# A change to a kernel

A Trainium2 kernel in raw Bass. Each change is traced through the code before it is run; then its result is given, and at the end why.

## The inputs

From the reference program:

~~~python
kernel_name = 'mk_gnn_ffn_d1_gnn_r8_8d9202'
~~~

The reference program's inputs, by name, type and shape:

~~~text
x: float32 [6250, 256]
src: int32 [206250]
dst: int32 [206250]
L0_gnn_W: float32 [256, 256]
L0_gnn_b: float32 [256]
L0_gnn_prelu_a: float32 [256]
L0_ffn_Wr: float32 [256, 8]
L0_ffn_br: float32 [8]
L0_ffn_W1: float32 [8, 256, 512]
L0_ffn_b1: float32 [8, 512]
L0_ffn_W2: float32 [8, 512, 256]
L0_ffn_b2: float32 [8, 256]
L0_ffn_gamma: float32 [256]
L0_ffn_beta: float32 [256]
~~~

## The kernel

This version passes the check below. Parts that the changes do not touch are left out, as marked.

~~~python
import itertools
from contextlib import ExitStack
import concourse.bass as bass
from concourse import mybir
ALU = mybir.AluOpType
ACT = mybir.ActivationFunctionType
AXX = mybir.AxisListType.X
F32 = mybir.dt.float32
F32R = mybir.dt.float32r
BF16 = mybir.dt.bfloat16
I32 = mybir.dt.int32
U32 = mybir.dt.uint32
ds = bass.ds
P = 128
# ... lines 15 to 17 left out
GN = 8
GROUPS = P // GN
CPG = 3
# ... lines 21 to 23 left out
STEPS = 4
SG = GROUPS // STEPS
SC = SG * CPG
PAIR = 2
HALF = 64
BOTH = HALF + ROWS
# ... lines 30 to 35 left out
GCH = 35
# ... lines 37 to 43 left out
def gnn_ffn_kernel(nc, a, out, E):
    x, src, dst, pairs = a["x"], a["src"], a["dst"], a["pairs"]
    N, D = out.shape
    NX, _, F = a["W1"].shape
    T = -(-N // P)
    REST = N - (T - 1) * P
    KD, KF = D // P, F // P
    COLS = edge_columns(E)
    EDGES = P * COLS
# ... lines 53 to 58 left out
    WIN_AT = [sum(hi - lo for lo, hi in WIN[:j]) * SG for j in range(CPG + 1)]
    HSTEPS = COLS // SC
    SEG = COLS // SEGS
    POS_BITS = SEG.bit_length()
    RSTEPS = SEGS * USED // SC
    NRANGE = COLS // RANGE
    BATCH = P * U
    MAXB = -(-EDGES // BATCH) + 1
    BIG = float(EDGES)
    CAP = float(-(-N * CAPACITY_FACTOR // NX))
    GT = 3
    NG = (T - 1) // GT
    HELD, FIRST, SQUARED, FIX_FROM, EARLY = 24, 12, 22, 22, 16
    FIX_ENDS = [min(HELD, max(0, t + 1 - FIX_FROM)) for t in range(T)]
    ROOT_AT, KEY_AT = 13, 7
    SPLIT = HELD + 3
    HOT_AT, COUNT_AT = SPLIT + 1, SPLIT + 6
# ... lines 76 to 82 stand in the diff
    GATHERED = sorted(d for first in GFIRST for d in range(first, T - 3, GCYCLE))
    FROM = 2
    DENSE = [d for d in range(T) if d not in GATHERED]
    ND, NGATH, ITEMS = len(DENSE), len(GATHERED), GCH + 1
    NP = (ND + 1) // 2
    def even_runs(cols):
        at = 0
        while at < len(cols):
            n = 1
            while at + n < len(cols) and cols[at + n] - cols[at + n - 1] == cols[min(at + 1, len(cols) - 1)] - cols[at]:
                n += 1
            yield at, n, cols[at], cols[at + 1] - cols[at] if n > 1 else 1
            at += n
    def picks(cols, every):
        for r in range(every):
            for at, n, col, step in even_runs(cols[r::every]):
                first = r + at * every
# ... lines 100 to 105 left out
    LAST = (ND - 1) % 2
    assert DENSE[ND - 3:] == [T - 3, T - 2, T - 1] and NGATH % len(GFIRST) == 0 and ROWS <= HALF
    def items(i, s):
        lo = FROM
        for m, d in enumerate(GATHERED):
            hi = DENSE.index(d + 1) + 1
            q, n = (i - lo) * STEPS + s, (hi - lo) * STEPS - 1
# ... lines 113 to 117 left out
        m, lo, hi = items(i, s)
        return [m * GCH + j for j in range(lo, hi) if j < GCH]
    def followers(i, s):
        return [n + RING for n in chunks(i, s) if n + RING < NGATH * GCH] if i < ND else []
    assert T % 4 == 1 and T == NG * GT + 1 and NG % 2 == 0
    assert T * P << POS_BITS < 1 << 24 and COLS % SEGS == 0 and SEG <= 256 and SEGS * USED % SC == 0
    assert HSTEPS % 2 == 0 and STEPS % 2 == 0 and KEYS <= 512 and MID <= 256
# ... lines 125 to 127 left out
    with ExitStack() as ctx:
        def sb(name, shape, dt=F32):
            return ctx.enter_context(nc.sbuf_tensor(name, shape, dt))
        def sem(name):
            return ctx.enter_context(nc.semaphore(name))
# ... lines 133 to 140 left out
        dinv = sb("dinv", [P, T])
        eps = sb("eps", [P, 1])
        neg_half = sb("neg_half", [P, 1])
        bias_bc = sb("bias_bc", [P, D])
# ... lines 145 to 171 left out
        hot_win = [[hot_key[:, k, WIN_AT[j]:WIN_AT[j + 1]].rearrange("p (b n c) -> p b n c", b=SG // PAIR, c=PAIR) for j in range(CPG)] for k in range(2)]
# ... lines 173 to 188 left out
        agg = sb("agg", [P, D])
        neg = sb("neg", [P, D])
# ... lines 191 to 198 left out
        TAB_AT = ADJ_AT + 2 * P * T * WORD
        REGION_END = TAB_AT + T * 2 * D * WORD
        W1_AT = ADJ_AT - EARLY_W1 * KD * F * WORD
        assert (NX - EARLY_W1) * KD * F <= P * T and LAST == 1
# ... lines 203 to 205 left out
        def tenants(at, end=REGION_END):
            place_at = [at]
# ... lines 208 to 221 left out
        W = room("W", [P, KD, D + 1])
        below = room("below", [P, NCUT, 2 * HALF])
        before = room("before", [T, NCUT, T])
# ... lines 225 to 240 left out
        tab = tenants(TAB_AT)("tab", [P, T, 2 * D], F32R)
        room = tenants(ADJ_AT)
        adj = [room(f"adj{k}", [P, P * T], F32R) for k in range(2)]
# ... lines 244 to 262 left out
        high = room("high", [P, COLS], BF16)
# ... lines 264 to 299 left out
        bank_pairs = [ctx.enter_context(nc.psum_tensor(f"banks{i}", [P, 2, 512], F32)) for i in range(4)]
        banks = [bank_pairs[i // 2][:, i % 2, :] for i in range(8)]
        h_ps, turn_ps, deg = banks[0:2], banks[2:4], banks[4]
        cum_ps, off_ps, flag_ps = banks[5], banks[6], banks[7]
        adj_ps, acc, zsum, rt_ps = banks[0:SG], banks[4:6], banks[6], banks[7]
        first_ps = banks[4:7]
        acc_row = banks[6]
        edge_ps = banks[7][:, 0:2 * BOTH]
        lim_ps = banks[0:2]
        table_ps = [banks[2][0:1, 128 * k:128 * k + T] for k in range(3)]
        zt_ps, h1_ps, y_ps = banks[0:2], banks[2:6], banks[6:8]
# ... lines 311 to 354 left out
        lo_made = sem("lo_made")
        h_kept = sem("h_kept")
        list_in = [sem(f"list_in{k}") for k in range(2)]
        own_dst_made = sem("own_dst_made")
        hot_row_made = sem("hot_row_made")
        row_in = [sem(f"row_in{u}") for u in range(RING)]
        row_used = sem("row_used")
        tile_by_sp = [sem(f"tile_by_sp{k}") for k in range(2)]
        x1_by_sp = [sem(f"x1_by_sp{k}") for k in range(2)]
        raw_in = [sem(f"raw_in{k}") for k in range(2)]
        raw_free = sem("raw_free")
        decoded = sem("decoded")
        edges_turned = sem("edges_turned")
        turned_kept = sem("turned_kept")
        hot_ready = sem("hot_ready")
        bank_ready = sem("bank_ready")
# ... lines 371 to 376 stand in the diff
        tile_in = [sem(f"tile_in{k}") for k in range(2)]
        x1_stored = [sem(f"x1_stored{k}") for k in range(2)]
        x1_out = sem("x1_out")
        zacc_clear = sem("zacc_clear")
        zsum_done = sem("zsum_done")
        g_dst_in = sem("g_dst_in")
        g_consts = sem("g_consts")
        g_pro = sem("g_pro")
        h_stored = sem("h_stored")
        lim_turned = sem("lim_turned")
        table_made = sem("table_made")
        table_ready = sem("table_ready")
        src_in = [sem(f"src_in{h}") for h in range(len(PARTS))]
        dst_in = sem("dst_in")
        dst_free = sem("dst_free")
        rows_in = [sem(f"rows_in{u}") for u in range(U)]
# ... lines 393 to 442 left out
        def sums_free(eng, d):
            eng.wait_ge(epi, d * EPI + (2 * EPI + 2))
        def tile(buf, t):
            return buf[:, ds(t, 1), :].rearrange("p o d -> p (o d)")
        def high_part(t):
            return tab[:, t, 0:D]
        def low_part(t):
            return tab[:, t, D:2 * D]
# ... lines 451 to 461 left out
        def block_edges(eng, d):
            return (eng.value_load(table[0:1, 0, ds(d, 1)], min_val=0, max_val=EDGES),
                    eng.value_load(table[0:1, 1, ds(d, 1)], min_val=1, max_val=MAXB),
                    eng.value_load(table[0:1, 2, ds(d, 1)], min_val=0, max_val=MAXB * T))
        def x1_group(g, n):
            return x1_dram[ds(g * (GT * P), n * P), :].rearrange("(t p) d -> p t d", p=P)
# ... lines 468 to 470 left out
        def first_layer(e, cols):
            return W1a[:, ds(e, 1), :, cols].rearrange("p o k f -> p (o k) f")
        def load_W2(eng, k):
            eng.wait_ge(rt, ROUTE_IX)
            e = chosen(eng, k)
            eng.dma_start(b2e[:, k, :], a["b2"][ds(e, 1), :].to_broadcast([P, D])).then_inc(b2_in[k], 16)
            eng.dma_start(W2e[:, k, :, :], a["W2"][ds(e, 1), :, :].rearrange("e (k p) d -> p (e k) d", p=P)).then_inc(w2_in[k], 16)
        @block.sync
        def _(sp):
            sp.sem_inc(res_free, 2)
            sp.dma_start(dst_all[:, 0:COLS], dst[0:EDGES].rearrange("(p c) -> p c", p=P)).then_inc(edges_in, 16)
            with nc.allow_non_contiguous_dma(reason="the edge after each partition's last, once"):
# ... lines 483 to 488 left out
            for buf, name in ((bias_bc, "b"), (slope_bc, "prelu_a")):
# ... lines 490 to 494 left out
            def load_list(m):
                at = sp.value_load(list_starts[0:1, m:m + 1], min_val=0, max_val=2 * EDGES)
                sp.dma_start(lists[:, m % 2, :, :], pairs.rearrange("e s -> (e s)")[ds(at, 2 * P * GCH)].rearrange("(p c s) -> p c s", c=GCH, s=2)).then_inc(list_in[m % 2], 16)
            with sp.If(is_dense(sp)):
                for d in range(2):
                    sp.dma_start(xin[:, d, :], x[d * P:(d + 1) * P, :]).then_inc(tile_by_sp[d], 16)
                for lo, hi in TABLE_PARTS:
# ... lines 502 to 505 left out
                    sp.dma_start(h_table[lo * P:hi * P, :].rearrange("(t p) d -> p t d", p=P), tab[:, lo:hi, :].bitcast(F32)).then_inc(h_kept, 16)
# ... lines 507 to 510 left out
                for d in range(T):
                    sp.wait_ge(epi, d * EPI + (2 * EPI + 5))
# ... lines 513 to 526 left out
            with sp.Else():
# ... lines 528 to 530 left out
                sp.dma_start(h_table.rearrange("(t p) d -> p t d", p=P), tab[:, :, :].bitcast(F32)).then_inc(h_stored, 16)
                sp.wait_ge(table_ready, 1)
                with sp.Fori(0, T) as d:
                    start, n, first = block_edges(sp, d)
                    with sp.Fori(0, n) as j:
                        b = first + j
                        at = nc.s_assert_within(start + j * BATCH, 0, EDGES, skip_runtime_bounds_check_because="a block's last batch starts before its last edge")
                        def edges(t, lo, hi):
                            return t[ds(at, BATCH)].rearrange("(p u) -> p u", u=U)[:, lo:hi]
# ... lines 540 to 546 left out
            def store(t, kk, n):
                sp.wait_ge(done, t * 2 + (2 * GT * 2 + 2))
                sp.dma_start(out[ds(t * P, n), :], res[0:n, kk, :]).then_inc(res_stored[kk], 16)
# ... lines 550 to 564 left out
        def _(pool):
# ... lines 566 to 597 left out
            def load_tile(d, k):
                g.dma_start(xin[:, k, :], x[ds(d * P, P), :]).then_inc(tile_in[k], 16)
# ... lines 600 to 602 left out
            def store_x1(d, k):
                hold(pool, epi, d * EPI + (2 * EPI + 5))
                g.dma_start(x1_dram[ds(d * P, P), :], x1[:, k, :]).then_inc(x1_stored[k], 16)
# ... lines 606 to 614 left out
            with pool.If(is_dense(pool)):
# ... lines 616 to 636 left out
                def ends(i):
                    for n in followers(i, STEPS - 1):
                        gather(n)
                    if i % 2 and i + 5 < ND:
                        load_edges((i + 5) // 2)
                    for s in range(STEPS - 1):
# ... lines 643 to 650 left out
                for i in range(ND):
# ... lines 652 to 658 left out
                pool.wait_ge(acc_ready, T - 1)
                load_W1(EARLY_W1, NX)
            with pool.Else():
# ... lines 662 to 683 left out
                pool.wait_ge(acc_ready, T)
# ... lines 685 to 687 left out
            def power(t):
                hold(pool, norm, t * NORM + 3 * NORM)
                g.tensor_tensor(rstdf[:, ds(t, 1)], vare[:, ds(t, 1)], neg_half[:, :], ALU.pow).then_inc(pow_ready, 1)
# ... lines 691 to 711 left out
        def _(dve):
# ... lines 713 to 720 left out
            dve.sem_inc(epi, 2 * EPI)
# ... lines 722 to 741 left out
            step(v.scalar_tensor_tensor(out=mark[1][:, :], in0=dst_all[:, 0:COLS], scalar=float(1 << POS_BITS), in1=position[:, :],
                                        op0=ALU.mult, op1=ALU.add))
            dve.wait_ge(w_mean, 1)
            for k in range(KD):
                v.scalar_tensor_tensor(out=W[:, k, 1:D + 1], in0=cum_ps[:, 0:D], scalar=-1.0 / D, in1=W[:, k, 1:D + 1],
                                       op0=ALU.mult, op1=ALU.add).then_inc(w_centred, 1)
            dve.wait_ge(rise_made, 1)
            settled()
            step(v.scalar_tensor_tensor(out=mark[0][:, :], in0=rise[:, :], scalar=0.0, in1=mark[1][:, :], op0=ALU.is_gt, op1=ALU.mult))
# ... lines 751 to 757 left out
            v.tensor_scalar(over_run[:, :], runs[:, :, USED], 0.0, None, ALU.is_gt, ALU.add, accum_out=overfull[:, :]).then_inc(found, 1)
# ... lines 759 to 780 left out
            with dve.If(by_runs(dve)):
                for c in range(RSTEPS):
# ... lines 783 to 791 left out
                    v.tensor_tensor(hot_run[k], hot_run[k], by_pair(2), ALU.mult).then_inc(ones_ready, 1)
                    if c:
                        x_stats(dve_tiles[c - 1:c])
            with dve.Else():
                pro[0] = among
                x_stats(dve_tiles[0:RSTEPS - 1])
                def degree_step(c, k):
                    dve.wait_ge(counted, c + 1)
                    one_hot(hot_src[:, k, :, :], iota_src[:, :, :], low7[:, ds(c * SC, SC)]).then_inc(ones_ready, 1)
                    one_hot(hot_blk[k], iota_src[:, 0:T, :], high[:, ds(c * SC, SC)]).then_inc(ones_ready, 1)
# ... lines 802 to 805 left out
                v.tensor_copy(high[:, :], high_i[:, :]).then_inc(gen_hist, 1)
# ... lines 807 to 810 left out
            at = RSTEPS - 1
# ... lines 812 to 814 left out
            x_stats(dve_tiles[at:at + 2])
            settled()
            step(v.tensor_scalar(row_key[:, :], row_g[:, :], float(-KEYS), float(-MID), ALU.mult, ALU.add))
# ... lines 818 to 822 left out
            v.tensor_scalar(deg_loop[:, :], deg_sb[:, :], 1.0, None, ALU.add).then_inc(deg_kept, 1)
            def root_of(lo, hi):
                v.scalar_tensor_tensor(out=scale[:, lo:hi], in0=xmv[:, lo:hi, 1], scalar=LN_EPS, in1=deg_loop[:, lo:hi],
                                       op0=ALU.add, op1=ALU.mult).then_inc(root_in, 1)
# ... lines 827 to 829 left out
            x_stats(dve_tiles[at + 2:at + 3])
# ... lines 831 to 833 left out
            v.scalar_tensor_tensor(out=first_key[:, :], in0=block_key[:, :], scalar=float(P * T), in1=row_key[:, :].to_broadcast([BOTH, NP]),
                                   op0=ALU.mult, op1=ALU.add).then_inc(decoded, 1)
            x_stats(dve_tiles[at + 3:at + 7])
# ... lines 837 to 839 left out
            step(v.scalar_tensor_tensor(out=later[:, 0, :], in0=cut[:, 0, :], scalar=float(P), in1=cut[:, 2, :], op0=ALU.add, op1=ALU.min))
# ... lines 841 to 845 left out
            step(v.scalar_tensor_tensor(out=later[:, 1, :], in0=later[:, 0, :], scalar=float(P), in1=cut[:, 4, :], op0=ALU.add, op1=ALU.min))
# ... lines 847 to 850 left out
            v.tensor_scalar(width[:, :, :], width[:, :, :], float(P), None, ALU.is_gt, ALU.add, accum_out=lost[:, :]).then_inc(lost_made, 1)
            v.tensor_scalar(wide_block[:, :], wide_block[:, :], float(P * GCH), None, ALU.is_gt, ALU.add, accum_out=over_wide[:, :]).then_inc(lost_made, 1)
            step(v.tensor_scalar(pick[:, 0, :], cut[:, 0, :], row_is[:, 0:1], None, ALU.mult))
            settled()
            step(v.scalar_tensor_tensor(out=pick[:, 1, :], in0=later[:, 0, :], scalar=row_is[:, 1:2], in1=pick[:, 0, :], op0=ALU.mult, op1=ALU.add))
            settled()
            step(v.scalar_tensor_tensor(out=pick[:, 0, :], in0=later[:, 1, :], scalar=row_is[:, 2:3], in1=pick[:, 1, :], op0=ALU.mult, op1=ALU.add))
            settled()
            for lo, hi, cols in HALVES:
                for slots, blocks in cols:
                    v.tensor_scalar(starts[lo:hi, slots], pick[lo:hi, 0, blocks], 2.0, None, ALU.mult).then_inc(starts_ready, 1)
            for slots, blocks in LISTED:
                v.tensor_scalar(list_starts[:, slots], pick[0:1, 0, blocks], 2.0, None, ALU.mult).then_inc(starts_ready, 1)
            dve.wait_ge(root_made, 2)
            v.reciprocal(dinv[:, :], sd[:, :]).then_inc(scale_ready, 1)
            v.reciprocal(scale[:, 0:FIRST], sd1[:, 0:FIRST]).then_inc(scale_ready, 1)
            x_stats(dve_tiles[at + 7:at + 9])
            dve.wait_ge(flag_made, 1)
            v.tensor_copy(flag[:, :], flag_ps[0:1, 0:1]).then_inc(flag_ready, 1)
            x_stats(dve_tiles[at + 9:])
# ... lines 871 to 879 left out
            def low_of(t):
                dve.wait_ge(hi_made, t - HELD + 1)
                v.scalar_tensor_tensor(out=low_part(t), in0=h_ps[t % 2][:, 1:D + 1], scalar=scale[:, t:t + 1],
                                       in1=high_part(t).bitcast(F32), op0=ALU.mult, op1=ALU.subtract).then_inc(lo_made, 1)
            def fix_low(t):
                dve.wait_ge(hi_fixed, t + 1)
                v.scalar_tensor_tensor(out=low_part(t), in0=unscaled(t), scalar=scale[:, t:t + 1],
                                       in1=high_part(t).bitcast(F32), op0=ALU.mult, op1=ALU.subtract).then_inc(lo_fixed, 1)
            def last_tiles(between):
                lows = FIX_ENDS[HELD - 3]
                for t in range(lows):
                    fix_low(t)
                for t in range(HELD, T):
                    low_of(t)
                    if t in between:
                        between[t]()
                    for u in range(FIX_ENDS[t - 3], FIX_ENDS[t - 2]):
                        fix_low(u)
# ... lines 898 to 911 stand in the diff
                dve.wait_ge(epi, e + 3)
                v.scalar_tensor_tensor(out=agg[:, :], in0=agg[:, :], scalar=0.0, in1=neg[:, :], op0=ALU.max, op1=ALU.add).then_inc(epi, 1)
            def x1_stats(d, k, alone):
                e = d * EPI + 2 * EPI
                dve.wait_ge(epi, e + 4)
                if alone:
                    dve.wait_ge(tile_in[k], d * 16 + 16)
                    dve.wait_ge(x1_out, d + 2)
                else:
                    landed, value = tile_landed(d)
                    dve.wait_ge(landed, value)
                    if d >= 2:
                        landed, value = x1_landed(d - 2)
                        dve.wait_ge(landed, value)
                v.tensor_tensor(x1[:, k, :], xin[:, k, :], agg[:, :], ALU.add).then_inc(epi, 1)
                hold(dve, epi, e + 5)
                v.bn_stats(stats[:, :], x1[:, k, :]).then_inc(epi, 1)
                hold(dve, epi, e + 6)
                v.bn_aggr(mvb[:, :], stats[:, :]).then_inc(epi, 1)
            dve.wait_ge(zacc_clear, 1)
            def x1_norm(d, k, n=P):
                hold(dve, sd2_made, d * 2 + 2)
                v.reciprocal(rstd[:, ds(d, 1)], sd[:, 0:1]).then_inc(epi, 1)
                hold(dve, epi, d * EPI + 3 * EPI)
                dve.wait_ge(zsum_done, d + 2)
                v.scalar_tensor_tensor(out=zacc[0:n, :], in0=x1[0:n, k, :], scalar=rstd[0:n, ds(d, 1)], in1=zacc[0:n, :],
                                       op0=ALU.mult, op1=ALU.add).then_inc(zsum_done, 1)
            def shifts(lo, hi, means):
                dve.wait_ge(epi, (hi + 2) * EPI)
                v.scalar_tensor_tensor(out=shift[:, lo:hi], in0=means, scalar=-1.0, in1=rstd[:, lo:hi], op0=ALU.mult, op1=ALU.mult).then_inc(shift_ready, 1)
            def shift_total():
                dve.wait_ge(shift_ready, 1)
                v.tensor_reduce(shift_sum[:, :], shift[:, 0:T - 1], AXX, ALU.add).then_inc(shift_ready, 1)
            with dve.If(is_dense(dve)):
                def decode(q):
# ... lines 947 to 952 left out
                    v.scalar_tensor_tensor(out=place_row[:, :], in0=blk_i[:, :], scalar=float(-P), in1=source, op0=ALU.mult, op1=ALU.add).then_inc(decoded, 1)
                    v.scalar_tensor_tensor(out=wide[:, :], in0=target, scalar=float(T), in1=blk_i[:, :], op0=ALU.mult, op1=ALU.add).then_inc(decoded, 1)
                    dve.wait_ge(decoded, q * 4 + 4)
                    dve.sem_inc(raw_free, 1)
                    v.tensor_scalar(key_row[:, :], wide[:, :], first_key[:, q:q + 1], float(MID), ALU.add, ALU.min).then_inc(decoded, 1)
                def add_loop(i):
                    dve.wait_ge(bank_kept, i * (STEPS * SG) + (STEPS * SG + SG))
                    own = adj[i % 2][:, DENSE[i] * P:(DENSE[i] + 1) * P]
                    v.tensor_tensor(own, own.bitcast(F32), ident[:, :], ALU.add).then_inc(loop_added, 1)
                def rows_turned(b, v_):
                    at = b % 2 * HALF
                    return turned[:, b // 2 % 2, v_, at:at + ROWS]
                def source_rows(b, s):
# ... lines 966 to 968 left out
                    dve.wait_ge(bank_ready, b * (STEPS * SG) + (s + 1) * SG)
                    v.tensor_tensor(hot_src[:, kk, :, :].rearrange("p n (j c) -> p n j c", j=CPG), iota_src[:, :, :].rearrange("p n (j c) -> p n j c", j=CPG),
                                    rows_turned(b, 0).rearrange("p (o j g) -> p o j g", o=1, j=CPG)[:, :, :, s * SG:(s + 1) * SG].to_broadcast([P, P, CPG, SG]),
                                    ALU.is_equal).then_inc(hot_ready, 1)
                def key_rows(b, s, j):
                    lo, hi = WIN[j]
                    at = j * GROUPS + s * SG
                    shape = [P, SG // PAIR, hi - lo, PAIR]
                    v.tensor_tensor(hot_win[s % 2][j], iota_key[:, lo:hi, :].rearrange("p (o n) c -> p o n c", o=1).to_broadcast(shape),
                                    rows_turned(b, 1)[:, at:at + SG].rearrange("p (b o c) -> p b o c", o=1, c=PAIR).to_broadcast(shape),
# ... lines 979 to 983 left out
                def own_nodes(i):
                    for s in range(STEPS):
                        m, lo, hi = items(i, s)
                        if lo == 0 and hi:
# ... lines 988 to 990 left out
                            v.tensor_scalar(own_dst[:, :], lists[:, m % 2, :, 1], -1.0, float(P * GATHERED[m]), ALU.mult, ALU.add).then_inc(own_dst_made, 1)
                def rows_of(b):
# ... lines 993 to 996 left out
                    if b % 2 and b + 1 < ND:
# ... lines 998 to 1001 left out
                    if beside:
                        x1_sum(d - 1, acc_row)
# ... lines 1004 to 1008 left out
                    elif b > 1:
                        x1_sum(d, acc[k])
                    hot_step(b, 3)
                    if beside:
                        x1_norm(d - 1, (d - 1) % 2)
                        x1_sum(d, acc[k])
# ... lines 1015 to 1020 left out
                for s in range(STEPS):
                    at = HOT_AT + s * (1 + CPG)
                    between[at] = lambda s=s: source_rows(0, s)
                    for j in range(CPG):
                        between[at + 1 + j] = lambda s=s, j=j: key_rows(0, s, j)
                last_tiles(between)
                v.tensor_copy(ident_r[:, :], ident[:, :]).then_inc(consts, 1)
                for b in range(1, ND):
                    rows_of(b)
            with dve.Else():
# ... lines 1031 to 1052 left out
                gstep(v.scalar_tensor_tensor(out=hit[:, :, :], in0=cand[:, :, :], scalar=float(1 - P), in1=hit[:, :, :], op0=ALU.is_ge, op1=ALU.mult))
                gsettled()
                gstep(v.scalar_tensor_tensor(out=cand[:, :, :], in0=over_blocks(gpos), scalar=-BIG, in1=hit[:, :, :], op0=ALU.add, op1=ALU.mult))
# ... lines 1056 to 1058 left out
                gstep(v.scalar_tensor_tensor(out=cand[:, :, :], in0=over_blocks(gpos), scalar=float(RANGE), in1=hit[:, :, :], op0=ALU.add, op1=ALU.mult))
# ... lines 1060 to 1066 left out
                gstep(v.scalar_tensor_tensor(out=span[:, 0:1], in0=span[:, 0:1], scalar=BIG, in1=span[:, 1:2], op0=ALU.add, op1=ALU.min))
# ... lines 1068 to 1070 left out
                gstep(v.tensor_scalar(over[:, :], batch_starts[:, :], span[:, 2:3], None, ALU.is_lt, ALU.add, accum_out=span[:, 3:4]))
# ... lines 1072 to 1079 left out
                def gathered_block(d, nodes):
                    _, n, first = block_edges(dve, d)
                    with dve.Fori(0, n) as j:
# ... lines 1083 to 1085 left out
                        v.tensor_scalar(dst_loc[:, :], dst_ix[:, :], block_node[:, ds(d, 1)], None, ALU.subtract).then_inc(loc_ready, 1)
# ... lines 1087 to 1089 left out
                            dve.wait_ge(slot_free, b * U + (u + 1))
                            v.tensor_scalar(onehot[:, u, :], iota[:, :], dst_loc[:, u:u + 1], None, ALU.is_equal).then_inc(onehot_ready, 1)
                    x1_sum(d, acc[0])
                    x1_stats(d, 0, 1)
                    x1_norm(d, 0, nodes)
                with dve.Fori(0, T - 1) as d:
                    gathered_block(d, P)
                gathered_block(T - 1, REST)
                shifts(0, T - 1, mean[:, 0:T - 1])
                shift_total()
                shifts(T - 1, T, mean[:, T - 1:T])
            with dve.If(is_dense(dve)):
                x1_norm(T - 3, (T - 3) % 2)
                x1_sum(T - 2, acc[1 - LAST])
                x1_stats(T - 2, (T - 2) % 2, 0)
                add_loop(ND - 1)
# ... lines 1106 to 1112 stand in the diff
                shifts(T - 1, T, mvb[:, 0:1])
            rs = [0]
            def rstep(ins):
                rs[0] += 1
                ins.then_inc(rt, 1)
            def rsettled():
                dve.wait_ge(rt, rs[0])
            def row(i, n=NX):
                return route[0:1, i, 0:n]
            def cell(i):
                return route[0:1, 8, i:i + 1]
            def low_z(g, k, n, q):
                dve.wait_ge(zh_kept, g * KD + (KD + q + 1))
                v.tensor_tensor(zTl[:, k, q, 0:n], zt_ps[q][:, 0:n], zTh[:, k, q, 0:n].bitcast(F32), ALU.subtract).then_inc(zl_kept, 1)
            def split_z(g, k, n):
                for q in range(KD):
# ... lines 1129 to 1135 left out
            rstep(v.tensor_scalar(zmean[:, :], zsum[:, 0:KD], 1.0 / N, None, ALU.mult))
            dve.wait_ge(rt_pe, 1)
            rstep(v.scalar_tensor_tensor(out=row(0), in0=rt_ps[0:1, 0:NX], scalar=-1.0, in1=br[:, :], op0=ALU.mult, op1=ALU.subtract))
# ... lines 1139 to 1145 left out
            rstep(v.tensor_scalar(row(2), row(10), cell(2), float(N), ALU.mult, ALU.mult))
            rstep(v.tensor_scalar(row(1), row(10), cell(2), None, ALU.mult))
# ... lines 1148 to 1150 left out
            rstep(v.tensor_scalar(row(4), row(3), CAP, 1.0, ALU.mult, ALU.min))
            rsettled()
            rstep(v.scalar_tensor_tensor(out=row(5), in0=row(1), scalar=-1.0, in1=row(4), op0=ALU.mult, op1=ALU.mult))
# ... lines 1154 to 1165 left out
            rstep(v.tensor_scalar(row(9, TOP_K), row(7, TOP_K), cell(5), -1.0, ALU.mult, ALU.mult))
# ... lines 1167 to 1172 left out
            rstep(v.tensor_scalar(row(11, TOP_K), row(10, TOP_K), cell(7), None, ALU.mult))
            assert rs[0] == ROUTE_W
            dve.wait_ge(b1_turned, 1)
            for k, e in enumerate((e0, e1)):
                v.tensor_copy(b1e[:, k, :], zsum[:, ds(e * KF + P, KF)]).then_inc(b1_ready, 1)
# ... lines 1178 to 1186 left out
            def prepare(g, k, n):
                dve.wait_ge(done, g * (2 * GT) + 2 * GT)
                dve.wait_ge(z_made, g * GT + n)
                v.tensor_tensor(zb[:, k, 0:n, :], zf[:, k, 0:n, :], bc(b2w, n), ALU.add).then_inc(prep, 1)
                v.tensor_tensor(x1b[:, k, 0:n, :], x1f[:, k, 0:n, :], bc(beta_bc, n), ALU.add).then_inc(prep, 1)
            def out_stats(g, k, m, halves=2):
# ... lines 1193 to 1198 left out
                v.tensor_tensor(pre[:, m, :], y[:, 0:D], zb[:, k, m, :], ALU.add).then_inc(norm, 3 - halves)
                if halves == 2:
                    hold(dve, norm, e + 1)
                    v.tensor_tensor(pre[:, m, :], y[:, D:2 * D], pre[:, m, :], ALU.add).then_inc(norm, 1)
# ... lines 1203 to 1207 left out
                v.tensor_scalar(vare[:, ds(t, 1)], mvf[:, m, 1:2], LN_EPS, None, ALU.add).then_inc(norm, 1)
            def out_centre(g, k, m):
                v.scalar_tensor_tensor(out=pre[:, m, :], in0=pre[:, m, :], scalar=mvf[:, m, 0:1], in1=gamma_bc[:, :],
                                       op0=ALU.subtract, op1=ALU.mult).then_inc(done, 1)
            def out_scale(g, k, m):
# ... lines 1213 to 1217 left out
                v.scalar_tensor_tensor(out=res[:, (k * GT + m) % 2, :], in0=pre[:, m, :], scalar=rstdf[:, ds(t, 1)], in1=x1b[:, k, m, :],
                                       op0=ALU.mult, op1=ALU.add).then_inc(done, 1)
# ... lines 1220 to 1232 left out
            v.tensor_tensor(x1b[:, 0, :, :], x1f[:, 0, :, :], bc(beta_bc, GT), ALU.add).then_inc(x1b_first, 1)
# ... lines 1234 to 1242 left out
            rstep(v.tensor_scalar(b2w[:, :], b2e[:, 0, :], wts[:, 0:1], None, ALU.mult))
            rsettled()
            rstep(v.scalar_tensor_tensor(out=b2w[:, :], in0=b2e[:, 1, :], scalar=wts[:, 1:2], in1=b2w[:, :],
                                         op0=ALU.mult, op1=ALU.add))
            assert rs[0] == ROUTE_B2
            split_g(0, 0, GT * P, range(2, CF))
            for k in range(TOP_K):
                dve.wait_ge(w_split, 2 * TOP_K + k + 1)
                rstep(v.scalar_tensor_tensor(out=W2l[:, k, :, :], in0=W2e[:, k, :, :], scalar=wts[:, k:k + 1],
                                             in1=W2h[:, k, :, :].bitcast(F32), op0=ALU.mult, op1=ALU.subtract))
# ... lines 1253 to 1255 left out
            v.tensor_tensor(zb[:, 0, :, :], zf[:, 0, :, :], bc(b2w, GT), ALU.add).then_inc(prep, PREP)
# ... lines 1257 to 1271 left out
            out_stats(NG, 0, 0, halves=1)
# ... lines 1273 to 1275 left out
        def _(act):
            s = nc.scalar
            act.sem_inc(bank_kept, SG)
# ... lines 1279 to 1296 left out
            def square(t):
                act.wait_ge(y_kept, t + 1)
                s.activation(agg[:, :], xs[:, t, :], ACT.Square, scale=1.0 / ROOT, bias=y_tab[:, t, D - 1:D],
# ... lines 1300 to 1331 left out
            def deviation(d):
                act.wait_ge(epi, d * EPI + (2 * EPI + 7))
                s.copy(mean[:, ds(d, 1)], mvb[:, 0:1]).then_inc(sd2_made, 1)
                s.activation(sd[:, 0:1], mvb[:, 1:2], ACT.Sqrt, bias=eps[:, :]).then_inc(sd2_made, 1)
            def normalise_again(g, k, n, loaded, first=0):
# ... lines 1337 to 1339 left out
                for m in range(first, n):
                    t = g * GT + m
                    s.activation(zf[:, k, m, :], x1f[:, k, m, :], ACT.Identity, scale=rstd[:, ds(t, 1)], bias=shift[:, ds(t, 1)]).then_inc(z_made, 1)
# ... lines 1343 to 1351 left out
            with act.If(is_dense(act)):
# ... lines 1353 to 1355 left out
                def keep_counts(b, k, s_):
                    for j in range(SG // 2):
                        act.wait_ge(bank_ready, b * (STEPS * SG) + (s_ * SG + 2 * j + 2 + 2 * SG))
                        at = (s_ * SG + 2 * j) * GN
                        s.copy(adj[k][:, :].rearrange("p (q n) -> p q n", n=P)[:, :, at:at + 2 * GN].rearrange("p q (b n) -> p q b n", b=2),
                               bank_pairs[j][:, :, 0:KEYS].rearrange("p b (n q) -> p q b n", q=T)).then_inc(bank_kept, 2)
                def keep_first(i):
                    act.wait_ge(bank_ready, i + 1 + 2 * SG)
                    s.copy(adj[0][:, :].rearrange("p (q n) -> p q n", n=P)[:, :, i * GN:(i + 1) * GN],
                           first_ps[i % 3][:, 0:KEYS].rearrange("p (n q) -> p q n", q=T)).then_inc(bank_kept, 1)
                def hot_rows(i, s_):
                    made = chunks(i, s_) if i < ND else []
# ... lines 1368 to 1381 left out
                def counts(b):
# ... lines 1383 to 1387 left out
                    for s_ in range(STEPS):
                        keep_counts(b, k, s_)
                        if s_ == 1 and b % 2 and b + 1 < ND:
# ... lines 1391 to 1393 left out
                        hot_rows(b - 1 + (s_ + 1) // STEPS, (s_ + 1) % STEPS)
# ... lines 1395 to 1397 left out
                for b in range(1, ND):
# ... lines 1399 to 1402 left out
                act.wait_ge(epi, (T - 1) * EPI + (2 * EPI + 7))
# ... lines 1404 to 1454 left out
        def _(pe):
            mm = nc.tensor.matmul
            pe.sem_inc(counted, 2)
            pe.sem_inc(bank_ready, 2 * SG)
# ... lines 1459 to 1464 left out
            for q in range(KD):
                last = mm(cum_ps[:, 0:D], ones[:, :], W[:, q, 1:D + 1], start=(q == 0), stop=(q == KD - 1))
            last.then_inc(w_mean, 1)
            def turn_x(t):
# ... lines 1469 to 1473 left out
                for q in range(KD):
                    last = nc.tensor.transpose(turn_ps[t % 2][:, q * P:(q + 1) * P], xs[:, t, q * P:(q + 1) * P], ident[:, :])
                last.then_inc(x_turned, 1)
            def make_h(t):
# ... lines 1478 to 1482 left out
                for q in range(KD):
                    last = mm(h_ps[t % 2][:, 0:D + 1], xT[t % 4][:, q * P:(q + 1) * P], W[:, q, :], start=(q == 0), stop=(q == KD - 1))
                last.then_inc(h_made, 1)
# ... lines 1486 to 1496 left out
            mm(flag_ps[0:1, 8:9], unsorted[:, :], ones[:, 0:1], start=True, stop=False)
            mm(flag_ps[0:1, 8:9], overfull[:, :], ones[:, 0:1], start=False, stop=True).then_inc(runs_checked, 1)
            tiles(5, 7)
            with pe.If(by_runs(pe)):
                for c in range(RSTEPS):
                    k = c % 2
                    pe.wait_ge(ones_ready, c * 2 + 2)
                    for q in range(SC):
                        last = mm(deg[:, 0:T], hot_src[:, k, :, q], hot_run[k][:, q // PAIR, :, q % PAIR],
                                  start=(c == 0 and q == 0), stop=True, skip_group_check=True)
                    last.then_inc(counted, 1)
# ... lines 1508 to 1510 left out
            with pe.Else():
                pe.wait_ge(consts, N_CONSTS)
                mm(deg[:, 0:T], zero[:, :], zero[:, 0:T], start=True, stop=True)
                def count(c, k):
                    pe.wait_ge(ones_ready, c * 2 + 2)
                    for q in range(SC):
                        last = mm(deg[:, 0:T], hot_src[:, k, :, q], hot_blk[k][:, :, q], start=False, stop=True, skip_group_check=True)
                    last.then_inc(counted, 1)
# ... lines 1519 to 1524 left out
            at = 6 + RSTEPS
            pe.wait_ge(consts, N_CONSTS)
            pe.wait_ge(deg_kept, 1)
            mm(cum_ps[0:T, 0:BOTH], deg_sb[:, :], ones[:, 0:BOTH], start=True, stop=True).then_inc(cum_made, 1)
            tiles(at, at + 1)
            pe.wait_ge(total_kept, 1)
            mm(off_ps[0:BOTH, 0:NCUT * T], total[:, :], before[:, :, :].rearrange("p i t -> p (i t)"), start=True, stop=True)
            for i in range(NCUT):
                last = mm(off_ps[0:BOTH, i * T:(i + 1) * T], below[:, i, 0:BOTH], deg_sb[:, :], start=False, stop=True, skip_group_check=True)
            last.then_inc(off_made, 1)
            tiles(at + 1, at + 4)
            pe.wait_ge(lost_made, 2)
            mm(flag_ps[0:1, 0:1], unsorted[:, :], ones[:, 0:1], start=True, stop=False)
            mm(flag_ps[0:1, 0:1], over_wide[:, :], ones[0:1, 0:1], start=False, stop=False)
            mm(flag_ps[0:1, 0:1], lost[0:ROWS, :], ones[0:ROWS, 0:1], start=False, stop=True).then_inc(flag_made, 1)
            tiles(at + 4, SPLIT)
            pe.wait_ge(weights_in, N_WEIGHTS)
            def logits():
                pe.wait_ge(rt, 1)
                for q in range(KD):
                    last = mm(rt_ps[0:1, 0:NX], zmean[:, q:q + 1], Wr[:, q, :], start=(q == 0), stop=(q == KD - 1))
                last.then_inc(rt_pe, 1)
            def zacc_sums():
                mm(zsum[:, 0:KD], ones[:, :], shift_sum[:, :].to_broadcast([P, KD]), start=True, stop=True, skip_group_check=True)
                for q in range(KD):
                    mm(zsum[:, q:q + 1], zacc[:, q * P:(q + 1) * P], ones[:, 0:1], start=False, stop=True, skip_group_check=True)
            def last_shift():
                pe.wait_ge(shift_ready, 3)
                mm(zsum[:, 0:KD], ones[0:REST, :], shift[0:REST, T - 1:T].to_broadcast([REST, KD]), start=False, stop=True, skip_group_check=True).then_inc(zsum_ready, 1)
            def stay_warm(n):
                for _ in range(n):
                    mm(banks[2][:, :], hot_src[:, 0, :, 0], hot_key[:, 0, 0:512], start=True, stop=True)
            def turn_z(g, k, n):
# ... lines 1558 to 1560 left out
                for m in range(n):
                    for q in range(KD):
                        last = nc.tensor.transpose(zt_ps[q][:, m * P:(m + 1) * P], zf[:, k, m, q * P:(q + 1) * P], ident[:, :])
                last.then_inc(z_turned, 1)
# ... lines 1565 to 1568 left out
            with pe.If(is_dense(pe)):
                def turn_edges(q):
# ... lines 1571 to 1573 left out
                    for i, row in enumerate((place_row, key_row)):
                        last = mm(edge_ps[:, i * BOTH:(i + 1) * BOTH], row[:, :], order[:, :], start=True, stop=True)
                    last.then_inc(edges_turned, 1)
                def count_edges(b, s):
                    kk = s % 2
                    pe.wait_ge(hot_ready, b * ((1 + CPG) * STEPS) + (1 + CPG) * (s + 1))
                    for g in range(SG):
                        pe.wait_ge(bank_kept, b * (STEPS * SG) + (s * SG + g + 1))
                        for j, (lo, hi) in enumerate(WIN):
                            last = mm(adj_ps[g][:, lo:hi], hot_src[:, kk, :, j * SG + g], hot_win[kk][j][:, g // PAIR, :, g % PAIR],
                                      start=(j == 0), stop=True, skip_group_check=True)
                        last.then_inc(bank_ready, 1)
                def count_first(i):
                    s, g = i // SG, i % SG
                    pe.wait_ge(hot_ready, (1 + CPG) * (s + 1))
                    if i > 2:
                        pe.wait_ge(bank_kept, SG + i - 2)
                    for j, (lo, hi) in enumerate(WIN):
                        last = mm(first_ps[i % 3][:, lo:hi], hot_src[:, s % 2, :, j * SG + g], hot_win[s % 2][j][:, g // PAIR, :, g % PAIR],
                                  start=(j == 0), stop=True, skip_group_check=True)
                    last.then_inc(bank_ready, 1)
                def add_rows(i, lo, hi):
                    k, d = i % 2, DENSE[i]
                    order_of = [q for q in range(T) if q != d] + [d]
                    for at in range(lo, hi):
# ... lines 1599 to 1605 stand in the diff
                def add_gathered(i, s):
                    m, lo, hi = items(i, s)
                    for j in range(lo, hi):
                        n = m * GCH + j
                        if j == 0 and m == 0:
                            pe.wait_ge(consts, N_CONSTS + 1)
                        if j == 0 and m:
                            sums_free(pe, GATHERED[m - 1])
                        if j < GCH:
                            pe.wait_ge(hot_row_made, n + 1)
                            pe.wait_ge(row_in[n % RING], n // RING * 16 + 16)
                            mm(acc_row[:, :], hot_row[:, n % RING, :], row[:, n % RING, :], start=(j == 0), stop=False, skip_group_check=True).then_inc(row_used, 1)
                        else:
                            mm(acc_row[:, :], ident_r[:, :], tab[:, GATHERED[m], :], start=False, stop=True, skip_group_check=True).then_inc(acc_ready, 1)
                def window(i):
                    for s in range(STEPS):
                        if i and i + 1 < ND:
                            count_edges(i + 1, s)
                        if s == 1 and i and i % 2 == 0 and i + 2 < ND:
                            turn_edges((i + 2) // 2)
                        if s == 0:
                            pe.wait_ge(bank_kept, i * (STEPS * SG) + (STEPS * SG + SG))
# ... lines 1628 to 1630 left out
                        add_rows(i, cuts[s], cuts[s + 1])
                        if i == 0:
                            count_edges(1, s)
                            if s == 1:
                                turn_edges(1)
                turn_edges(0)
                for t in range(SPLIT, T):
                    tiles(t, t + 1)
                    if t >= COUNT_AT:
                        count_first(t - COUNT_AT)
                tab_made(pe)
                pe.wait_ge(bank_kept, SG + GROUPS)
                for i in range(ND):
                    window(i)
                turn_z(0, 0, GT)
                stay_warm(WARM[0])
# ... lines 1647 to 1659 stand in the diff
                pe.wait_ge(consts, N_CONSTS + 1)
                pe.wait_ge(g_pro, G_LIM)
                for k in range(2):
                    last = nc.tensor.transpose(lim_ps[k][0:T, 0:P], lim[:, k, :], ident[:, :])
                last.then_inc(lim_turned, 1)
                pe.wait_ge(g_pro, G_SPAN)
                for k, (col, mat) in enumerate(((0, ident[0:T, 0:T]), (3, ident[0:T, 0:T]), (3, before[:, 0, :]))):
                    last = mm(table_ps[k], span[:, col:col + 1], mat, start=True, stop=True)
                last.then_inc(table_made, 1)
                pe.wait_ge(table_ready, 1)
                with pe.Fori(0, T) as d:
                    _, n, first = block_edges(pe, d)
                    pe.wait_ge(epi, d * EPI + EPI + 2)
                    mm(acc[0][:, :], ident_r[:, :], tile(tab, d), start=True, stop=True)
                    with pe.Fori(0, n) as j:
                        b = first + j
                        for u in range(U):
                            pe.wait_ge(onehot_ready, b * U + (u + 1 + U))
                            pe.wait_ge(rows_in[u], (b + 1) * 16)
                            mm(acc[0][:, :], onehot[:, u, :], rows[:, u, :], start=False, stop=True, skip_group_check=True).then_inc(slot_free, 1)
                    pe.wait_ge(slot_free, (first + n + 1) * U)
                    pe.sem_inc(acc_ready, 1)
# ... lines 1682 to 1688 left out
            def hidden(g, k, n, between=None):
                pe.wait_ge(zl_kept, g * KD + 2 * KD)
                for e in range(TOP_K):
                    if e and between:
                        between()
                    for f in range(KF):
# ... lines 1695 to 1700 left out
                        for i, (w, z, q) in enumerate(terms):
                            if opens and i == 2 * KD:
                                pe.wait_ge(rt, LOW_W1[e] + half)
                            last = mm(h1_ps[c % 4][:, 0:n], w[:, e, q, f * P:(f + 1) * P], z[:, k, q, 0:n],
                                      start=(i == 0), stop=(i == len(terms) - 1))
                        last.then_inc(h1_made, 1)
            def output(g, k, n, between=None, halves=2):
                pe.wait_ge(rt, ROUTE_END)
                pe.wait_ge(gl_made, g * CF + (CF + GF))
                for m in range(n):
# ... lines 1711 to 1714 left out
                    for c in range(CF):
                        if halves == 2:
                            mm(y[:, 0:2 * D], gh[:, k, c, m * P:(m + 1) * P], W2s[:, c // KF, c % KF, :, :].rearrange("p h d -> p (h d)"),
                               start=(c == 0), stop=False, skip_group_check=True)
                        else:
                            mm(y[:, 0:D], gh[:, k, c, m * P:(m + 1) * P], W2h[:, c // KF, c % KF, :], start=(c == 0), stop=False, skip_group_check=True)
                            mm(y[:, 0:D], gh[:, k, c, m * P:(m + 1) * P], W2l[:, c // KF, c % KF, :], start=False, stop=False, skip_group_check=True)
                        last = mm(y[:, 0:D], gl[:, k, c, m * P:(m + 1) * P], W2h[:, c // KF, c % KF, :],
                                  start=False, stop=(c == CF - 1), skip_group_check=True)
                    last.then_inc(y_made, 1)
            def share_weights():
                pe.wait_ge(rt, ROUTE_W)
                mm(rt_ps[:, 64:64 + TOP_K], ones[0:1, :], route[0:1, 11, 0:TOP_K], start=True, stop=True).then_inc(rt_pe, 1)
# ... lines 1728 to 1740 left out
            output(NG, 0, 1, halves=1)
# ... lines 1742 to 1770 left out
~~~

## The check

Each version is built for the chip and then run in the instruction-level simulator with its race detector on. The run must end, and the outputs must be finite and agree with the reference within bounds. A version can fail by a data race, a semaphore race, a deadlock, NaN or inf, wrong values, a read of memory that it has not written, or a refusal by the build. The simulator fills memory that was never written with NaN and refuses most reads of bytes that still belong to an earlier tile. The race detector takes semaphore waits and drains, with what follows from them, as order. Queue order serves between TensorE's matmuls and transposes, except in the row-tile case below; on another engine it does not order a compute instruction's write after an earlier compute instruction's read, whatever the distance. It also counts as data races, when nothing orders them, two engines on one PSUM bank and 32-partition quadrant, reads included; two matmuls from different row tiles of one tiling mode into one bank and quadrant; and two Pool instructions in which different Q7 cores both read or both write the same 16 partitions, the cores being counted from each operand's start partition. A wait on an engine's compute instruction covers its earlier compute instructions. Most reads of SBUF or PSUM bytes last written under another tensor's name are refused, padding included.

## Change 1, to the kernel above

~~~diff
--- before.py
+++ after.py
@@ -76,7 +76,7 @@
     assert COUNT_AT + GROUPS == T
     assert FIX_ENDS[-1] == HELD and FIX_ENDS[HELD - 1] < FIRST
     ROOT = float(D) ** 0.5
-    WARM = (9, 5)
+    WARM = (9, 3, 1, 4, 5)
     CF = TOP_K * KF
     GF = 4
     EARLY_W1 = 2
@@ -371,6 +371,7 @@
         bank_kept = sem("bank_kept")
         loop_added = sem("loop_added")
         acc_ready = sem("acc_ready")
+        low_summed = sem("low_summed")
         epi = sem("epi")
         sd2_made = sem("sd2_made")
         squared = sem("squared")
@@ -898,14 +899,25 @@
                 for u in range(FIX_ENDS[T - 3], HELD):
                     fix_low(u)
                 dve.wait_ge(weights_in, N_WEIGHTS)
-            def x1_sum(d, sums):
+            def x1_sum(d, sums, rest=None):
                 e = d * EPI + 2 * EPI
                 dve.wait_ge(epi, e)
-                dve.wait_ge(acc_ready, d + 1)
-                v.scalar_tensor_tensor(out=neg[:, :], in0=sums[:, D:2 * D], scalar=dinv[:, ds(d, 1)], in1=bias_bc[:, :],
-                                       op0=ALU.mult, op1=ALU.add).then_inc(epi, 1)
+                low, high = sums[:, D:2 * D], sums[:, 0:D]
+                if rest is None:
+                    dve.wait_ge(acc_ready, d + 1)
+                    v.scalar_tensor_tensor(out=neg[:, :], in0=low, scalar=dinv[:, ds(d, 1)], in1=bias_bc[:, :],
+                                           op0=ALU.mult, op1=ALU.add).then_inc(epi, 1)
+                else:
+                    dve.wait_ge(low_summed, 1)
+                    v.scalar_tensor_tensor(out=agg[:, :], in0=low, scalar=dinv[:, ds(d, 1)], in1=bias_bc[:, :],
+                                           op0=ALU.mult, op1=ALU.add).then_inc(low_summed, 1)
+                    dve.wait_ge(low_summed, 2)
+                    v.scalar_tensor_tensor(out=neg[:, :], in0=high, scalar=dinv[:, ds(d, 1)], in1=agg[:, :],
+                                           op0=ALU.mult, op1=ALU.add).then_inc(epi, 1)
+                    high = rest
+                    dve.wait_ge(acc_ready, d + 1)
                 dve.wait_ge(epi, e + 1)
-                v.scalar_tensor_tensor(out=agg[:, :], in0=sums[:, 0:D], scalar=dinv[:, ds(d, 1)], in1=neg[:, :],
+                v.scalar_tensor_tensor(out=agg[:, :], in0=high, scalar=dinv[:, ds(d, 1)], in1=neg[:, :],
                                        op0=ALU.mult, op1=ALU.add).then_inc(epi, 1)
                 dve.wait_ge(epi, e + 2)
                 v.scalar_tensor_tensor(out=neg[:, :], in0=agg[:, :], scalar=0.0, in1=slope_bc[:, :], op0=ALU.min, op1=ALU.mult).then_inc(epi, 1)
@@ -1106,7 +1118,7 @@
                 x1_norm(T - 2, (T - 2) % 2)
                 shifts(0, T - 1, mean[:, 0:T - 1])
                 shift_total()
-                x1_sum(T - 1, acc[LAST])
+                x1_sum(T - 1, acc[LAST], banks[3][:, 0:D])
                 x1_stats(T - 1, (T - 1) % 2, 0)
                 dve.wait_ge(sd2_made, (T - 1) * 2 + 1)
                 v.reciprocal(rstd[:, T - 1:T], sd[:, 0:1]).then_inc(epi, 1)
@@ -1599,7 +1611,17 @@
                         q = order_of[at]
                         if q == d:
                             pe.wait_ge(loop_added, i + 1)
+                        if i == ND - 1 and hi == T:
+                            if at == lo:
+                                pe.wait_ge(bank_kept, ND * (STEPS * SG) + SG)
+                            last = mm(acc[k][:, D:2 * D], adj[k][:, q * P:(q + 1) * P], tab[:, q, D:2 * D], start=False, stop=(at == T - 1), skip_group_check=True)
+                            continue
                         last = mm(acc[k][:, :], adj[k][:, q * P:(q + 1) * P], tab[:, q, :], start=(at == 0), stop=(at == T - 1), skip_group_check=True)
+                    if i == ND - 1 and hi == T:
+                        last.then_inc(low_summed, 1)
+                        for at in range(lo, hi):
+                            q = order_of[at]
+                            last = mm(banks[3][:, 0:D], adj[k][:, q * P:(q + 1) * P], tab[:, q, 0:D], start=(at == lo), stop=(at == T - 1), skip_group_check=True)
                     if hi == T:
                         last.then_inc(acc_ready, 1)
                 cuts = [T * s // STEPS for s in range(STEPS + 1)]
@@ -1647,13 +1669,16 @@
                 pe.wait_ge(zsum_done, T + 1)
                 pe.wait_ge(shift_ready, 2)
                 zacc_sums()
+                stay_warm(WARM[1])
                 pe.wait_ge(epi, (T + 2) * EPI)
                 for q in range(KD):
                     mm(zsum[:, q:q + 1], x1[0:REST, (T - 1) % 2, q * P:(q + 1) * P], rstd[0:REST, T - 1:T], start=False, stop=True, skip_group_check=True)
                 last_shift()
+                stay_warm(WARM[2])
                 logits()
+                stay_warm(WARM[3])
                 last_turns()
-                stay_warm(WARM[1])
+                stay_warm(WARM[4])
             with pe.Else():
                 tiles(SPLIT, T)
                 tab_made(pe)
~~~

### Trace

1. The hunks in order.
   - `WARM` grows from two entries to five.
   - `low_summed` is a new semaphore.
   - `x1_sum` gains `rest`. With it, DVE writes `agg` from the low half, then `neg` from the partial high half, then `agg` from `rest`.
   - The `x1_sum(T - 1, ...)` call passes `banks[3][:, 0:D]`.
   - `add_rows` splits the last quarter of block ND-1: low halves go into `acc[k][:, D:2 * D]`, high halves into bank 3.
   - The PE tail gets three more `stay_warm` runs, on bank 2.

2. Which call takes the new path in `add_rows`? `window` calls `add_rows(i, cuts[s], cuts[s + 1])` with `cuts = T * s // STEPS`, so `hi == T` only at s=3. For i = ND-1, k = (ND-1) % 2 = LAST = 1, so `acc[1]` is bank 5. With T % 4 == 1 and T = 4m+1, the cuts are 0, m, 2m, 3m, T, so lo = 3m > 0 and the last quarter has m+1 rows. Earlier quarters write all 512 columns with `start=(at == 0)`.

3. Are the sums complete? Columns D:2D of bank 5 get rows 0..3m-1 from the full matmuls and 3m..T-1 from the low ones, with start=False onto bits already set, so they add. Columns 0:D of bank 5 hold rows 0..3m-1. Bank 3 gets rows 3m..T-1, and `start=(at == lo)` clears stale count bits there. The Trainium skill's PSUM page says the clear covers the written bank and quadrants only, so bank 5's bits stay. Every row is counted once in each half.

4. Columns 0:D of bank 5 never see stop=True. Is a read of them a fault? The skill's PSUM page says `last_mm` behaves as flag 0 and allows a synchronised read in the middle of a group. The printed `output` does the same: `y[:, 0:2 * D]` has stop=False throughout, and DVE reads `y[:, D:2*D]`. The new matmuls also carry `skip_group_check=True`. Closed.

5. Is bank 3 free when PE opens it? It is `adj_ps[3]`, read by ACT in `keep_counts` through `bank_pairs[1]`. ACT starts `bank_kept` at SG=4 and adds 16 per block, so all ND blocks give ND*16+4. The new wait is `ND * (STEPS * SG) + SG`, exactly this. It is reachable: `window` at s=0 already waits `i*16 + 16 + 4`, the same number for i = ND-1. No new deadlock arises there.

6. The diagonal row is last in `order_of`, so `loop_added >= ND` is waited before the last low matmul. The high loop comes later in the queue and is covered. On DVE, `add_loop(ND - 1)` precedes `x1_sum(T - 1, ...)`, so the DVE wait on `low_summed` does not stand before the increment that PE needs. No cycle.

7. Semaphore values: PE makes `low_summed` 1 on its last low matmul. DVE waits 1, issues the `agg` write that makes it 2, then waits 2. The DVE increment cannot precede PE's, so wait 1 can be met only by PE and wait 2 needs both. No race.

8. PSUM overlap: after `low_summed` 1, DVE reads bank 5 twice. That increment covers all earlier matmuls into bank 5. PE meanwhile writes bank 3, then `turn_z` on banks 0 and 1, `stay_warm` on bank 2, and `zacc_sums` on bank 6. DVE reads bank 3 only after `acc_ready >= T`, now set by the last bank 3 matmul. `h1_ps` reaches banks 3 and 5 in `hidden`, which follows routing and so follows `x1_sum(T - 1)`. `last_turns` has its body left out, but it is queued after `logits`, whose `rt >= 1` needs `zmean`, later in DVE's chain. It cannot meet the DVE read of bank 3.

9. SBUF hazards on `agg`: the last earlier reader is the `x1` add of T-2, whose `epi` increment lies below e = (T+1)*EPI, and `dve.wait_ge(epi, e)` comes first. `neg` was last read by the max step of T-2, covered alike. The new `agg` write is followed by `wait_ge(low_summed, 2)` before the `neg` instruction reads it. The later overwrite of `agg` waits `epi >= e + 1`, which is the completion of that read and also makes `neg` visible. The skill's VectorE page warns that queue order does not make a read after write safe; each one here has a wait.

10. Did the meaning of `epi` change? The count is still four per `x1_sum`, but e+1 may now arrive before `acc_ready` T. Does someone release `adj[1]` or `tab` on e+1? The printed waits are e+4, e+5, e+7 and multiples of EPI. All need e+2, whose instruction follows `acc_ready >= T`. `load_W1(EARLY_W1, NX)` waits T-1 and fills at most P*T words, which is `adj[0]` by the assert with LAST == 1; the new matmuls read `adj[1]`. Closed for the printed lines.

11. Operands: each new VectorE instruction has one PSUM tensor, an SBUF pointer scalar and one SBUF tensor, all starting at partition 0 with fp32 output. The matmul outputs are D columns inside one bank, and the inputs are the same F32R tensors. `dinv` and `bias_bc` are long written. One more semaphore is taken; the total cannot be formed from the printed lines.

12. Values: low*dinv + bias, plus partial*dinv, plus rest*dinv equals the old result but for fp32 rounding order. The bias enters once. With `rest=None`, the other callers keep the old sequence.

13. The warm matmuls: do they read overwritten bytes or collide? They read `hot_src[:, 0, :, 0]` and `hot_key[:, 0, 0:512]`. The old version read the same after `last_turns`, and that position still holds 5 runs, so the new reads all lie between an earlier and a later read of the same bytes. Bank 2 has no reader there: ACT's last read is behind `bank_kept`. Bank 6's accumulation between `zacc_sums` and `last_shift` is untouched, since the bank 2 clear is per bank. Index 4 is the last of five entries.

14. Weighing: no fault found. The riskiest new access is PE's opening of bank 3 against ACT's `keep_counts` reads, closed by `pe.wait_ge(bank_kept, ND * (STEPS * SG) + SG)`. Next is DVE reading bank 5 while PE continues, closed by `low_summed` and the move to bank 3. What remains lies in the left-out lines. The forecast is a pass.

Verdict before the run: it passes the check (chance of passing: 90 in 100).

### Result

The version passed the check. It also gave the right result on a Trainium2 chip.

## Why change 1 passed

A near version failed with a data race:

~~~text
PsumBankConflict: PSUM bank conflict (core 0): DVE READ(banks2) and the earlier PE WRITE(banks2) both use PSUM bank 5, partitions 0-31, and nothing orders them: the earlier instruction is PE instruction #4428 and engine DVE is only synchronized with PE instructions through #4415.
Prior Instruction I-14934 :  PE Matmult out=[dt.float32@banks2_set+512:[[1024, 128], [1, 256]]] in=[dt.float32r@tab_72_set+24576:[[25088, 128], [1, 256]], dt.float32r@adj1_74_set+6144:[[6272, 128], [1, 128]]] start_tensor_calc=False stop_tensor_calc=True tile_size=(128, 128) tile_position=(0, 0)  update:S[acc_ready]++1
[cut]
~~~

From that version to this one (the hunks that bear on the fault; one other is left out):

~~~diff
--- before.py
+++ after.py
@@ -900,17 +900,23 @@
                     fix_low(u)
                 dve.wait_ge(weights_in, N_WEIGHTS)
-            def x1_sum(d, sums, halves=False):
+            def x1_sum(d, sums, rest=None):
                 e = d * EPI + 2 * EPI
                 dve.wait_ge(epi, e)
-                if halves:
+                low, high = sums[:, D:2 * D], sums[:, 0:D]
+                if rest is None:
+                    dve.wait_ge(acc_ready, d + 1)
+                    v.scalar_tensor_tensor(out=neg[:, :], in0=low, scalar=dinv[:, ds(d, 1)], in1=bias_bc[:, :],
+                                           op0=ALU.mult, op1=ALU.add).then_inc(epi, 1)
+                else:
                     dve.wait_ge(low_summed, 1)
-                else:
+                    v.scalar_tensor_tensor(out=agg[:, :], in0=low, scalar=dinv[:, ds(d, 1)], in1=bias_bc[:, :],
+                                           op0=ALU.mult, op1=ALU.add).then_inc(low_summed, 1)
+                    dve.wait_ge(low_summed, 2)
+                    v.scalar_tensor_tensor(out=neg[:, :], in0=high, scalar=dinv[:, ds(d, 1)], in1=agg[:, :],
+                                           op0=ALU.mult, op1=ALU.add).then_inc(epi, 1)
+                    high = rest
                     dve.wait_ge(acc_ready, d + 1)
-                v.scalar_tensor_tensor(out=neg[:, :], in0=sums[:, D:2 * D], scalar=dinv[:, ds(d, 1)], in1=bias_bc[:, :],
-                                       op0=ALU.mult, op1=ALU.add).then_inc(epi, 1)
                 dve.wait_ge(epi, e + 1)
-                if halves:
-                    dve.wait_ge(acc_ready, d + 1)
-                v.scalar_tensor_tensor(out=agg[:, :], in0=sums[:, 0:D], scalar=dinv[:, ds(d, 1)], in1=neg[:, :],
+                v.scalar_tensor_tensor(out=agg[:, :], in0=high, scalar=dinv[:, ds(d, 1)], in1=neg[:, :],
                                        op0=ALU.mult, op1=ALU.add).then_inc(epi, 1)
                 dve.wait_ge(epi, e + 2)
@@ -1113,5 +1119,5 @@
                 shifts(0, T - 1, mean[:, 0:T - 1])
                 shift_total()
-                x1_sum(T - 1, acc[LAST], halves=True)
+                x1_sum(T - 1, acc[LAST], banks[3][:, 0:D])
                 x1_stats(T - 1, (T - 1) % 2, 0)
                 dve.wait_ge(sd2_made, (T - 1) * 2 + 1)
@@ -1614,5 +1622,5 @@
                         for at in range(lo, hi):
                             q = order_of[at]
-                            last = mm(acc[k][:, 0:D], adj[k][:, q * P:(q + 1) * P], tab[:, q, 0:D], start=False, stop=(at == T - 1), skip_group_check=True)
+                            last = mm(banks[3][:, 0:D], adj[k][:, q * P:(q + 1) * P], tab[:, q, 0:D], start=(at == lo), stop=(at == T - 1), skip_group_check=True)
                     if hi == T:
                         last.then_inc(acc_ready, 1)
~~~

The easiest place to break is DVE reading the low sums of bank 5 while PE still has matmuls to do. The near version kept those matmuls in `acc[k][:, 0:D]`, the same bank. Its message names the pair: a PE write at `banks2_set+512`, bank 5, carrying `acc_ready`++, against a DVE read ordered only through PE #4415. From #4415 to #4428 are 13 instructions. The message's strides give T = 6272/128 = 49, so the last quarter has 49 - 36 = 13 rows, exactly the high-half matmuls after `low_summed`.

Disjoint columns do not help. The message and the skill's PSUM page agree that two engines conflict by bank and quadrant.

Here those 13 matmuls write `banks[3][:, 0:D]`. In the printed lines PE issues nothing more into bank 5 until `hidden`, behind the routing. DVE reads both halves of bank 5 after `low_summed` reaches 1, and reads `rest` only after `dve.wait_ge(acc_ready, d + 1)`. The sum stays whole: `start=(at == lo)` opens bank 3 afresh, and the third product adds `rest`. Bank 3's last ACT reads are covered by the wait for `ND * (STEPS * SG) + SG`, a value `window` already awaits at s = 0.

The trace in hindsight. The forecast was right. Step 8 decided it: DVE reads bank 5 while "PE meanwhile writes bank 3", and bank 3 is read only after `acc_ready`. Steps 3 and 5 support it; their counts hold, m+1 = 13 rows and ND*16+4.

Step 10 is false in "The printed waits are e+4, e+5, e+7 and multiples of EPI". `sums_free` waits e+2, `x1_sum` itself waits e+1, e+2 and e+3, and `x1_stats` holds on e+6. Its conclusion survives, since no printed wait outside `x1_sum` is met by e+1 alone.

Step 8 leaned on order for the left-out body of `last_turns`; step 11 left the semaphore total open. The pass settles both for this version.

To carry over. When a semaphore is moved earlier so that VectorE can read part of a PSUM sum while TensorE finishes the rest, check that the remaining matmuls write another bank (or quadrant), not merely other columns, and that the partial sums are added back together.
